# A change to a kernel

A Trainium2 kernel in Tile. Each change is traced through the code before it is run; then its result is given, and at the end why.

## The inputs

The reference program's inputs, by name, type and shape:

~~~text
x: float32 [16, 1024, 128]
adj: float32 [16, 1024, 1024]
nodemask: int32 [16, 1024]
L0_gnn_W_self_w: float32 [128, 128]
L0_gnn_W_self_b: float32 [128]
L0_gnn_W_nb_w: float32 [128, 128]
L0_gnn_W_nb_b: float32 [128]
L0_gnn_A1_w: float32 [256, 128]
L0_gnn_A1_b: float32 [128]
L0_gnn_A2_w: float32 [128, 1]
L0_gnn_A2_b: float32 [1]
L1_gnn_Wr1: float32 [128, 128]
L1_gnn_Wx1: float32 [128, 128]
L1_gnn_b1: float32 [128]
L1_gnn_g1: float32 [128]
L1_gnn_be1: float32 [128]
L1_gnn_Wr2: float32 [128, 128]
L1_gnn_Wx2: float32 [128, 128]
L1_gnn_b2: float32 [128]
L1_gnn_g2: float32 [128]
L1_gnn_be2: float32 [128]
L1_gnn_Wr3: float32 [128, 128]
L1_gnn_Wx3: float32 [128, 128]
L1_gnn_b3: float32 [128]
L1_gnn_g3: float32 [128]
L1_gnn_be3: float32 [128]
L1_gnn_Wl: float32 [384, 128]
L1_gnn_bl: float32 [128]
L2_gnn_W: float32 [128, 128]
L2_gnn_b: float32 [128]
L3_gnn_B: float32 [128, 128]
~~~

## The kernel

This version passes the check below. Parts that the changes do not touch are left out, as marked.

~~~python
from contextlib import ExitStack
import numpy as np
import concourse.bass as bass
import concourse.tile as tile
from concourse import mybir
from concourse._compat import with_exitstack
from concourse.masks import make_identity
F32 = mybir.dt.float32
F32R = mybir.dt.float32r
BF16 = mybir.dt.bfloat16
F16 = mybir.dt.float16
I32 = mybir.dt.int32
# ... lines 13 to 16 left out
PSUM = bass.MemoryType.PSUM
DRAM = bass.MemoryType.DRAM
B, N, F = 16, 1024, 128
P = 128
T = N // P
LN_EPS = 1e-5
# ... lines 23 to 30 left out
class Consts:
    pass
def load_consts(nc, cp, t):
    c = Consts()
# ... lines 35 to 37 left out
    nc.gpsimd.memset(c.eps, LN_EPS)
    c.mhalf = cp.tile([P, T], F32, name="mhalf")
    nc.gpsimd.memset(c.mhalf, -0.5)
    c.half = cp.tile([P, T], F32, name="half")
    nc.gpsimd.memset(c.half, 0.5)
    return c
def layernorm_tail(nc, small, c, z, mv, out):
    ve = small.tile([P, T], F32, name="ve")
    nc.gpsimd.tensor_tensor(ve, mv[:, :, 1], c.eps, ALU.add)
    rstd = small.tile([P, T], F32, name="rstd")
    nc.gpsimd.tensor_tensor(rstd, ve, c.mhalf, ALU.pow)
    for it in range(T):
        nc.vector.tensor_scalar(
            out[:, it, :], z[:, it, :], mv[:, it, 0:1], rstd[:, it : it + 1],
            op0=ALU.subtract, op1=ALU.mult,
        )
def row_stats(nc, small, z, mv, n=P):
    st = small.tile([P, 6], F32, name="st")
    nc.vector.bn_stats(st[:n], z)
    nc.vector.bn_aggr(mv, st[:n])
def load_mask(nc, cp, t):
    mask_i = cp.tile([P, B * T], I32, name="mask_i")
    nc.sync.dma_start(mask_i, t["mask_rows"])
    mf = cp.tile([P, B * T], F32, name="mf")
    nc.vector.tensor_copy(mf, mask_i)
    return mf
NG, W, C = 10, 104, 128
NP = NG * W
E = W + 1
LAST = N - (NG - 1) * W
BANDS = NG // 2
UNITS = NG + 1
CHUNKS = ((0, 4), (4, 8), (8, 11))
# ... lines 71 to 85 stand in the diff
    i = np.arange(P)
    same = i[:, None] == i[None, :]
    upper = i[:, None] < i[None, :]
    rank = np.zeros((P, E), np.float16)
    rank[:W, :W] = upper[:W, :W] + EDGE * same[:W, :W]
    rank[:W, W] = 1
    arrays["k_rank"] = rank
    offs = np.zeros((P, P), np.float16)
    offs[:W] = upper[:W]
    arrays["k_offs"] = offs
# ... lines 96 to 105 stand in the diff
    ep = ctx.enter_context(tc.tile_pool(name="t_e", bufs=1))
    cp = ctx.enter_context(tc.tile_pool(name="t_c", bufs=1))
    lp = ctx.enter_context(tc.tile_pool(name="t_l", bufs=2))
    sm = ctx.enter_context(tc.tile_pool(name="t_s", bufs=4))
    ps_w = ctx.enter_context(tc.tile_pool(name="t_pw", bufs=2, space=PSUM))
    ps_g = ctx.enter_context(tc.tile_pool(name="t_pg", bufs=3, space=PSUM))
    ps_a = ctx.enter_context(tc.tile_pool(name="t_pa", bufs=1, space=PSUM))
    def load(name, shape, dtype=F16):
        w = (cp if name == "k_id" else ep).tile(shape, dtype, name=name)
        nc.sync.dma_start(w, t[name])
        return w
    MT = [ep.tile([P, NG, (NG - 1) * W + P], F16, name=f"mask{i}") for i in range(2)]
    for m in MT:
        nc.gpsimd.memset(m[:W, :, N:], 0.0)
        nc.gpsimd.memset(m[64:W, NG - 1, :N], 0.0)
    QS = [ep.tile([P, UNITS, C], F16, name=f"qs{i}") for i in range(2)]
    for q in QS:
        nc.gpsimd.memset(q[:W, :, W:], 0.0)
# ... lines 124 to 137 stand in the diff
    k_id = load("k_id", [P, W])
    w_a2 = cp.tile([P, F], F32, name="w_a2")
    nc.sync.dma_start(w_a2, row_broadcast(t["L0_gnn_A2_w"], F))
    with tc.tile_pool(name="t_w", bufs=1) as wp:
        def weight(name, src, shape=[P, F]):
            w = wp.tile(shape, F32, name=name)
            nc.sync.dma_start(w, src)
            return w
        wsT = weight("wsT", t["wsT"])
        wnT = weight("wnT", t["wnT"])
        a1_i = weight("a1_i", t["L0_gnn_A1_w"][0:F, :])
        a1_j = weight("a1_j", t["L0_gnn_A1_w"][F : 2 * F, :])
        nc.sync.dma_start(w_all[:, :F], t["L0_gnn_W_nb_w"])
        nc.sync.dma_start(w_all[:, 3 * F :], t["L0_gnn_W_self_w"])
        pw = ps_w.tile([P, 512], F32, name="pw")
        nc.tensor.matmul(pw[:, :F], wsT, a1_i, start=True, stop=True)
        nc.tensor.matmul(pw[:, F : 2 * F], wnT, a1_j, start=True, stop=True)
        nc.scalar.copy(w_all[:, F : 3 * F], pw[:, : 2 * F])
# ... lines 156 to 158 left out
        nc.vector.tensor_copy(bs_all, bs.to_broadcast([P, P]))
        bn_all = wp.tile([P, P], F32, name="bn_all", tag="wnT")
        nc.vector.tensor_copy(bn_all, bn.to_broadcast([P, P]))
# ... lines 162 to 164 left out
        pw = ps_w.tile([P, 512], F32, name="pw")
        nc.tensor.matmul(pw[:, :F], bs_all, a1_i, start=True, stop=False)
        nc.tensor.matmul(pw[:, :F], bn_all, a1_j, start=False, stop=True)
        bias = wp.tile([P, 2, F], F32, name="bias")
        nc.vector.tensor_tensor(bias[:, 0, :], pw[:, :F], a1_b, ALU.add)
        nc.vector.tensor_tensor(bias[:, 1, :], row_s, row_n, ALU.add)
        rows = wp.tile([P, 2, F], F32, name="rows")
        part = wp.tile([P, 2, F], BF16, name="part")
        for k in range(3):
            nc.vector.tensor_copy(part, bias)
            nc.vector.tensor_tensor(bias, bias, part, ALU.subtract)
            if k == 0:
                nc.vector.tensor_scalar(rows, part, c.ident[:, 0:1], None, op0=ALU.mult)
            else:
                nc.vector.scalar_tensor_tensor(
                    rows, part, c.ident[:, k : k + 1], rows, op0=ALU.mult, op1=ALU.add
                )
        nc.vector.tensor_copy(bias3, rows)
    self_edge = cp.tile([P, B, NG], F32, name="self_edge")
    nc.sync.dma_start(self_edge, t["adj_diag"])
    nc.vector.tensor_scalar(self_edge, self_edge, 0.0, None, op0=ALU.is_gt)
    OWN = [ep.tile([P, NG, 2, F + 1], F32, name=f"own{i}") for i in range(2)]
    seen_one_way = cp.tile([P, B * BANDS, 2], F32, name="seen_one_way")
    seen_total = cp.tile([P, B], F32, name="seen_total")
    seen_score = cp.tile([P, B], F32, name="seen_score")
    seen_self = cp.tile([P, B * NG], F32, name="seen_self")
    seen_z = cp.tile([P, B * NG], F32, name="seen_z")
    for s in (seen_one_way, seen_total, seen_score, seen_self):
        nc.vector.memset(s, 0.0)
    nc.vector.memset(seen_z, 1.0)
    S = {}
    PA = [ps_a.tile([P, 512], F32, name=f"pa{k}") for k in range(3)]
    G3, OVER = 3 * (F + 1), 512 - 3 * (F + 1)
    def sums_of(s):
        if s < NG - 1:
# ... lines 200 to 519 stand in the diff
HALF = B // 2
def pattern_constants(arrays):
    i = np.arange(P)
    less = (i[:, None] < i[None, :]).astype(np.float16)
    same = (i[:, None] == i[None, :]).astype(np.float16)
    arrays["q_less"] = less
    arrays["q_slot"] = less - np.float16(1)
    arrays["q_same"] = same
    run = np.ones((P, N), np.float16)
    run[:, :P] = less + same * np.float16(1 + EDGE)
    arrays["q_run"] = run
    node = np.arange(1, N + 1).astype(np.float16)
    arrays["q_node"] = np.ascontiguousarray(np.broadcast_to(node.reshape(T, P).T[:, :, None], (P, T, P)))
    arrays["q_one_up"] = np.ascontiguousarray(np.broadcast_to(node[:P], (P, P)))
def rolling(tasks, most, lag):
    todo, active, ended = list(tasks), [], set()
    while todo or active:
        for task in list(todo):
            name, kind, steps, after = task
            same = [a for a in active if a[1] == kind]
            if len(same) < most[kind] and (not same or same[-1][3] >= lag) and ended.issuperset(after):
                active.append([name, kind, steps, 0])
                todo.remove(task)
        for a in list(active):
            try:
                next(a[2])
                a[3] += 1
            except StopIteration:
                active.remove(a)
                ended.add(a[0])
@with_exitstack
def phase_pattern(ctx, tc, t, c, mask_d, slots_d, x1_d, keep, flags):
# ... lines 552 to 555 left out
    wp = ctx.enter_context(tc.tile_pool(name="q_w", bufs=2))
    sm = ctx.enter_context(tc.tile_pool(name="q_s", bufs=4))
    lp = ctx.enter_context(tc.tile_pool(name="q_l", bufs=1))
    ps_s = ctx.enter_context(tc.tile_pool(name="q_ps", bufs=4, space=PSUM))
    ps_b = ctx.enter_context(tc.tile_pool(name="q_pb", bufs=2, space=PSUM))
    def load(name, shape, dtype=F16):
        w = kp.tile(shape, dtype, name=name)
        nc.sync.dma_start(w, t[name])
        return w
    less = load("q_less", [P, P])
    slot_m = load("q_slot", [P, P])
    same = load("q_same", [P, P])
    run = load("q_run", [P, N])
# ... lines 569 to 579 left out
    base = cp.tile([P, B, T, P], F16, name="base")
    RB = cp.tile([P, B, P], F16, name="rb")
    V = cp.tile([P, B, P], F32, name="v_all")
# ... lines 583 to 596 left out
    def slots(k, chosen, upto):
# ... lines 598 to 602 left out
        oh = wp.tile([P, T, P], F16, name="oh", bufs=3)
# ... lines 604 to 608 left out
    def nodes(k, oh, pc):
# ... lines 610 to 612 left out
        first = float(k % B * N)
# ... lines 614 to 616 left out
    def inner(k0, k1):
        k = slice(k0, k1)
        at = sm.tile([P, k1 - k0], F32, name="at")
# ... lines 620 to 629 left out
    def find(b):
# ... lines 631 to 659 left out
        for last in range(2):
# ... lines 661 to 671 left out
        oh = slots(b, cand, upto)
# ... lines 673 to 689 left out
        pg = ps_b.tile([P, T, P], F32, name="pg", tag="pb")
# ... lines 691 to 711 left out
        junk = sm.tile([P, P], BF16, name="junk_e", bufs=2)
        nc.vector.scalar_tensor_tensor(
            junk, pr[:, :P], num0[:, b : b + 1], half_same, op0=ALU.add, op1=ALU.mult,
            accum_out=early[:, b : b + 1],
# ... lines 716 to 719 left out
        pb = ps_b.tile([P, T, P], F32, name="pt", tag="pb")
# ... lines 721 to 736 left out
        def wide(name, dtype=F16):
# ... lines 738 to 767 left out
        nc.vector.scalar_tensor_tensor(up, rb, EDGE, rm, op0=ALU.is_ge, op1=ALU.is_gt)
        w1, w2 = tiny("w1"), tiny("w2")
        nc.vector.tensor_scalar(w1, h, EDGE, None, op0=ALU.add)
        nc.vector.scalar_tensor_tensor(w2, h, 2.0, big, op0=ALU.mult, op1=ALU.mult)
        nc.vector.tensor_scalar(w2, w2, EDGE, None, op0=ALU.add)
        py = ps_b.tile(shape, F32, name="py", tag="pb")
# ... lines 774 to 778 left out
        nc.vector.scalar_tensor_tensor(low, py, EDGE, y1, op0=ALU.is_ge, op1=ALU.mult)
# ... lines 780 to 789 left out
        own = wide("own")
# ... lines 791 to 804 left out
        pt = ps_b.tile(shape, F32, name="pt", tag="pb")
# ... lines 806 to 822 left out
        nc.scalar.activation(e1, pb, AF.Sign, bias=below[:, b : b + 1], scale=-1.0)
# ... lines 824 to 837 left out
        oh = slots(B + b, lone, upto)
# ... lines 839 to 873 left out
def phase_conv(ctx, tc, t, c, x1_d, x1T_d, slots_d, keep, uT_d):
    nc = tc.nc
    wp = ctx.enter_context(tc.tile_pool(name="b_w", bufs=2))
    cp = ctx.enter_context(tc.tile_pool(name="b_c", bufs=1))
    small = ctx.enter_context(tc.tile_pool(name="b_s", bufs=4))
    ps_q = ctx.enter_context(tc.tile_pool(name="b_pq", bufs=3, space=PSUM))
    ps_t = ctx.enter_context(tc.tile_pool(name="b_pt", bufs=2, space=PSUM))
    SETS = B + 4
    ORDER = [s for g in range(4) for s in (4 * g, 4 * g + 1, B + g, 4 * g + 2, 4 * g + 3)]
# ... lines 883 to 897 left out
        part = wp.tile([P, F], BF16, name="part", bufs=1)
# ... lines 899 to 912 left out
        shift = wp.tile([P, P], F32, name="shift", bufs=1)
        nc.vector.tensor_copy(shift, bn[:, 1:2].to_broadcast([P, P]))
        pt = ps_t.tile([P, 4, P], F32, name="pt")
# ... lines 916 to 918 left out
        pt = ps_t.tile([P, 4, P], F32, name="pt")
# ... lines 920 to 928 left out
    for layer in (1, 2, 3):
# ... lines 930 to 932 left out
        bias = wp.tile([P, F], F32, name="bias")
# ... lines 934 to 943 left out
        bias = spread(bias, "rows")
        if layer == 1:
            bias_u = bias
        H, Q, R, S, U = {}, {}, {}, {}, {}
# ... lines 948 to 963 left out
                    pt = ps_t.tile([P, 4, P], F32, name="pt")
# ... lines 965 to 969 left out
            pq = Q[i] = ps_q.tile([P, T, F], F32, name="pq")
# ... lines 971 to 980 left out
                    pt = ps_t.tile([P, 4, P], F32, name="pt")
# ... lines 982 to 1030 left out
                pt = ps_t.tile([P, 4, P], F32, name="pt")
# ... lines 1032 to 1053 left out
        mv = small.tile([P, 2], F32, name="mv")
# ... lines 1055 to 1064 left out
        sc = small.tile([P, 2], F32, name="sc")
# ... lines 1066 to 1090 left out
def phase_end(ctx, tc, t, c, x1_d, keep, uT_d, ys, out, flags):
# ... lines 1092 to 1094 left out
    wp = ctx.enter_context(tc.tile_pool(name="e_w", bufs=2))
    small = ctx.enter_context(tc.tile_pool(name="e_s", bufs=4))
    ps_p = ctx.enter_context(tc.tile_pool(name="e_pp", bufs=3, space=PSUM))
    ps_g = ctx.enter_context(tc.tile_pool(name="e_pg", bufs=3, space=PSUM))
    ps_t = ctx.enter_context(tc.tile_pool(name="e_pt", bufs=2, space=PSUM))
    S = {}
    def load(b):
        s = S[b] = Consts()
        s.x = wp.tile([P, T, F], F32, name="x", bufs=3)
        nc.sync.dma_start(s.x, x1_d[b].rearrange("(t p) f -> p t f", p=P))
        s.h = []
        for l in range(3):
            hT = wp.tile([P, N], F32, name=f"h{l}")
            nc.sync.dma_start(hT, uT_d[l][b])
            s.h.append(hT)
# ... lines 1110 to 1131 left out
            s.mv = small.tile([P, T, 2], F32, name="mv")
            s.rstd = small.tile([P, T], F32, name="rstd")
# ... lines 1134 to 1136 left out
        ve = small.tile([P, 4], F32, name="ve")
# ... lines 1138 to 1163 left out
            s.xT = wp.tile([P, N], F32, name="xT")
        pt = ps_t.tile([P, 4, P], F32, name="pt")
# ... lines 1166 to 1188 left out
        pg = ps_g.tile([P, F + 1], F32, name="pg")
# ... lines 1190 to 1197 left out
        pg = neighbours(b, it, vals[b % 2], F + 1)
# ... lines 1199 to 1217 left out
        pg = neighbours(b, it, s.v, F)
# ... lines 1219 to 1227 left out
            shift = small.tile([P, 4], F32, name="shift")
# ... lines 1229 to 1231 left out
    def store(b, half):
        s, y = S[b], ys[b % 2]
        for j in range(4):
            it = half * 4 + j
            nc.scalar.activation(
                y[:, it, :], s.x[:, it, :], AF.Identity, scale=s.rstd[:, it : it + 1],
                bias=s.shift[half][:, j : j + 1],
            )
        if half:
            nc.sync.dma_start(out[b].rearrange("(t p) f -> p t f", p=P), y)
    def negative(b, jt):
        junk = wp.tile([P, N], BF16, name="neg", bufs=1)
# ... lines 1244 to 1248 left out
    for half in range(2):
# ... lines 1250 to 1254 left out
    for half in range(2):
        turn(0, half)
    for half in range(2):
# ... lines 1258 to 1312 left out
    lp = ctx.enter_context(tc.tile_pool(name="a_l", bufs=2))
# ... lines 1314 to 1316 left out
    def load(name, src, shape):
        w = cp.tile(shape, F32, name=name)
        nc.sync.dma_start(w, src)
        return w
# ... lines 1321 to 1345 left out
        xT = lp.tile([P, N], F32, name="xT", bufs=1)
# ... lines 1347 to 1352 left out
        for w, bias, w2, bias2, to in (
            (w_self, b_self, a1_i, a1_b, d.aT), (w_nb, b_nb, a1_j, None, d.cT)
        ):
# ... lines 1356 to 1381 left out
        d.mv = lp.tile([P, T, 2], F32, name="mv_rows")
# ... lines 1383 to 1390 left out
        nc.vector.tensor_reduce(nmax, sc, AX.X, ALU.max, negate=True)
# ... lines 1392 to 1394 left out
        nc.scalar.activation(e, sc, AF.Exp, bias=nmax, accum_out=total)
# ... lines 1396 to 1399 left out
        for half in range(2):
# ... lines 1401 to 1425 left out
        xT1 = lp.tile([P, T, P], F32, name="x1T", tag="eT")
        for half in range(2):
# ... lines 1428 to 1433 left out
    for _ in prepare(0):
# ... lines 1435 to 1450 left out
            sc = ps_sc.tile([P, N], F32, name="sc")
# ... lines 1452 to 1473 left out
        for _ in g:
# ... lines 1475 to 1482 left out
    def load(name, src, shape):
        w = cp.tile(shape, F32, name=name)
        nc.sync.dma_start(w, src)
        return w
# ... lines 1487 to 1501 left out
    S = {}
    def build_rows(k, r0):
        if r0 == 0:
            S[k] = dp.tile([P, P, P], U8, name="S")
        ld = dp.tile([P, AC, P], F32, name="adj_seg")
# ... lines 1507 to 1514 left out
        ld = dp.tile([P, CH, P], U8, name="rt_seg")
# ... lines 1516 to 1539 left out
                    pt = ps_d.tile([P, 8, P], BF16, name="pt")
# ... lines 1541 to 1590 left out
    for _ in dilation():
# ... lines 1592 to 1600 left out
    ps_g = ctx.enter_context(tc.tile_pool(name="b_pg", bufs=4, space=PSUM))
# ... lines 1602 to 1614 left out
        bias = wp.tile([P, F], F32, name="bias")
# ... lines 1616 to 1619 left out
                pt = ps_t.tile([P, 4, P], F32, name="pt")
# ... lines 1621 to 1662 left out
                pg = ps_g.tile([P, F + 1], F32, name="pg")
# ... lines 1664 to 1675 left out
                junk = small.tile([P, F], F32, name="junk", bufs=2)
# ... lines 1677 to 1689 left out
        mv = small.tile([P, 2], F32, name="mv")
# ... lines 1691 to 1694 left out
        sc = small.tile([P, 2], F32, name="sc")
# ... lines 1696 to 1708 left out
    ps_g = ctx.enter_context(tc.tile_pool(name="c_pg", bufs=4, space=PSUM))
# ... lines 1710 to 1727 left out
        xT = wp.tile([P, N], F32, name="xT")
        for half in range(2):
            pt = ps_t.tile([P, 4, P], F32, name="pt")
# ... lines 1731 to 1734 left out
    S = {}
# ... lines 1736 to 1751 left out
        mv = small.tile([P, T, 2], F32, name="mv")
# ... lines 1753 to 1768 left out
        xT = turned(s.x)
# ... lines 1770 to 1775 left out
        mv = small.tile([P, T, 2], F32, name="mv")
        for it in range(T):
            pg = ps_g.tile([P, F + 1], F32, name="pg")
# ... lines 1779 to 1794 left out
        xT = turned(s.x)
# ... lines 1796 to 1800 left out
        mv = small.tile([P, T, 2], F32, name="mv")
        for it in range(T):
            pg = ps_g.tile([P, F + 1], F32, name="pg")
# ... lines 1804 to 1841 left out
    x1_d = [dram.tile([N, F], F32, name=f"x1_d{b}") for b in range(B)]
    x1T_d = dram.tile([B, F, N], F32, name="x1T_d")
    mask_d = dram.tile([B, N, N], F16, name="mask_d")
# ... lines 1845 to 1847 left out
    keep.index = cp.tile([P, 2 * B], I32, name="keep_index")
# ... lines 1849 to 1886 left out
    arrays = {k: np.ascontiguousarray(v) for k, v in inputs.items()}
# ... lines 1888 to 1918 left out
~~~

## The check

Each version is built for the chip and then run in the instruction-level simulator with its race detector on. The run must end, and the outputs must be finite and agree with the reference within bounds. A version can fail by a data race, a semaphore race, a deadlock, NaN or inf, wrong values, a read of memory that it has not written, or a refusal by the build. The simulator fills memory that was never written with NaN and refuses most reads of bytes that still belong to an earlier tile. Tile gives a tile its slot at its first write; tiles of one tag take their slots in the order in which the code first writes them, while other ready work may be reordered; a deadlock over slots is found when the kernel is built. The race detector takes semaphore waits and drains, with what follows from them, as order. Queue order serves between TensorE's matmuls and transposes, except in the row-tile case below; on another engine it does not order a compute instruction's write after an earlier compute instruction's read, whatever the distance. It also counts as data races, when nothing orders them, two engines on one PSUM bank and 32-partition quadrant, reads included; two matmuls from different row tiles of one tiling mode into one bank and quadrant; and two Pool instructions in which different Q7 cores both read or both write the same 16 partitions, the cores being counted from each operand's start partition. A wait on an engine's compute instruction covers its earlier compute instructions. Most reads of SBUF or PSUM bytes last written under another tensor's name are refused, padding included.

## Change 1, to the kernel above

~~~diff
--- before.py
+++ after.py
@@ -71,15 +71,6 @@
 EDGE = 256.0
 SCORE_MAX = 60.0
 FLAGS = 11
-def weave(*threads):
-    threads = [[g, n, 0] for g, n in threads if g is not None]
-    while threads:
-        t = min(threads, key=lambda x: x[2] / x[1])
-        try:
-            next(t[0])
-            t[2] += 1
-        except StopIteration:
-            threads.remove(t)
 def band(r):
     return [(i, j) for i in (r, NG - 1 - r) for j in range(i, NG)]
 def constants(arrays):
@@ -96,10 +87,20 @@
     step = (same.astype(np.float16) - (i[:, None] == i[None, :] + 1)).astype(np.float16)
     step[:, W:] = 0
     arrays["k_step"] = step
-    arrays["k_slot"] = np.ascontiguousarray(np.broadcast_to(i, (P, P)).astype(np.float16))
+    arrays["k_next"] = np.ascontiguousarray(np.broadcast_to(i + 1, (P, P)).astype(np.float16))
     arrays["k_slot_edge"] = np.ascontiguousarray(np.broadcast_to(i + EDGE, (P, P)).astype(np.float32))
     arrays["k_id"] = np.ascontiguousarray(np.broadcast_to(i[:W] + 1, (P, W)).astype(np.float16))
     arrays["k_id_col"] = (i[:, None] + 1).astype(np.float16)
+def as_traced(tc, first):
+    last = {}
+    for i in tc.nc.cur_bb.bb.instructions[first:]:
+        if i.engine in last:
+            tc.add_manual_dep(
+                i, last[i.engine].name,
+                mybir.DependencyInfo(mybir.DependencyClass.NoSync, mybir.DependencyReason.DATA),
+                reason="as_traced",
+            )
+        last[i.engine] = i
 @with_exitstack
 def phase_att(ctx, tc, t, c, x1_d, x1T_d, mask_d, flags):
     nc = tc.nc
@@ -124,14 +125,14 @@
     k_rank = load("k_rank", [P, E])
     k_offs = load("k_offs", [P, P])
     k_step = load("k_step", [P, P])
-    k_slot = load("k_slot", [P, C])
+    k_next = load("k_next", [P, C])
     k_slot_edge = load("k_slot_edge", [P, C], F32)
     k_id_col = load("k_id_col", [P, 1])
     w_all = ep.tile([P, 4 * F], F32, name="w_all")
     bias3 = ep.tile([P, 2, F], BF16, name="bias3")
     off_diag = ep.tile([P, W], F16, name="off_diag")
     nc.vector.tensor_scalar(off_diag, c.ident[:, :W], 0.0, None, op0=ALU.is_equal)
-    zeros = ep.tile([P, 512], BF16, name="zeros")
+    zeros = ep.tile([P, P], BF16, name="zeros")
     nc.vector.memset(zeros, 0.0)
     ones = ep.tile([P, W], BF16, name="ones_w")
     nc.vector.memset(ones, 1.0)
@@ -200,320 +201,434 @@
             return ((s // 3, s % 3 * (F + 1), slice(0, F + 1)),)
         return (0, G3, slice(0, OVER)), (1, G3, slice(OVER, F + 1))
     def clear(k):
-        nc.tensor.matmul(PA[k][:W], zeros[:, :W], zeros, start=True, stop=True, skip_group_check=True)
-    def masks(b):
-        mt = MT[b % 2]
-        engine, queue = (nc.gpsimd, nc.sync) if b else (nc.vector, nc.scalar)
-        for s in range(NG):
-            n = W if s < NG - 1 else LAST
-            ld = lp.tile([P, N], F32, name="ld")
-            queue.dma_start(ld[:n], t["adjT"][b, s * W : s * W + n, :])
-            engine.tensor_scalar(mt[:n, s, :N], ld[:n], 0.0, None, op0=ALU.is_gt)
-            d = mt[:n, s, s * W : (s + 1) * W]
-            engine.tensor_tensor(d, d, off_diag[:n], ALU.mult)
-            nc.sync.dma_start(mask_d[b, s * W : s * W + n, :], mt[:n, s, :N])
-            yield
-    def projections(b):
+        nc.tensor.matmul(
+            PA[k][:W].rearrange("p (a f) -> p a f", f=P), zeros[:, :W],
+            zeros.unsqueeze(1).to_broadcast([P, 4, P]), start=True, stop=True, skip_group_check=True,
+        )
+    def load_mask_rows(b, s):
+        n = W if s < NG - 1 else LAST
+        ld = lp.tile([P, N], F32, name="ld")
+        (nc.sync if b else nc.scalar).dma_start(ld[:n], t["adjT"][b, s * W : s * W + n, :])
+        return ld
+    def mask_rows(b, s, ld):
+        mt, n = MT[b % 2], W if s < NG - 1 else LAST
+        engine = nc.gpsimd if b else nc.vector
+        engine.tensor_scalar(mt[:n, s, :N], ld[:n], 0.0, None, op0=ALU.is_gt)
+        d = mt[:n, s, s * W : (s + 1) * W]
+        engine.tensor_tensor(d, d, off_diag[:n], ALU.mult)
+        return lambda: nc.sync.dma_start(mask_d[b, s * W : s * W + n, :], mt[:n, s, :N])
+    def begin(b):
         d = S[b] = Consts()
-        xT = lp.tile([P, NP], F32, name="xT", bufs=1)
-        nc.sync.dma_start(xT, t["xTp"][b])
+        d.xT = lp.tile([P, NP], F32, name="xT", bufs=1)
+        nc.sync.dma_start(d.xT, t["xTp"][b])
         d.parts = {}
         d.own = OWN[b % 2]
         nc.gpsimd.memset(d.own[:W, :, 0, F : F + 1], 1.0)
         d.sc = lp.tile([P, BANDS * UNITS * 2], F32, name="sc")
-        nc.vector.memset(d.sc, 0.0)
+        nc.gpsimd.memset(d.sc, 0.0)
         d.off = lp.tile([P, BANDS * UNITS], F32, name="off")
-        nc.vector.memset(d.off, 0.0)
-        for s in (*range(4, NG), *range(4)):
-            pw = ps_w.tile([P, 512], F32, name="pw")
+        nc.gpsimd.memset(d.off, 0.0)
+    def projection(b, s):
+        d = S[b]
+        def products():
+            pw = d.pw = ps_w.tile([P, 512], F32, name="pw")
             nc.tensor.matmul(
-                pw[:W], xT[:, s * W : (s + 1) * W], w_all, start=True, stop=False, skip_group_check=True
+                pw[:W], d.xT[:, s * W : (s + 1) * W], w_all, start=True, stop=False, skip_group_check=True
             )
             nc.tensor.matmul(
                 pw[:W].rearrange("p (a f) -> p a f", f=F)[:, 1::2, :], ones, bias3, start=False, stop=True,
                 skip_group_check=True,
             )
+        def readers():
+            pw = d.pw
             hi = d.parts[s] = lp.tile([P, 2, 3 * F], F32R, name=f"parts{s}", bufs=1 if s < 4 else 2)
             z = sm.tile([P, F], F32, name="z_self", bufs=2)
             nc.scalar.copy(hi[:W, 0, :], pw[:W, : 3 * F])
+            nc.scalar.copy(z[:W], pw[:W, 2 * F : 3 * F])
             nc.scalar.copy(d.own[:W, s, :, :F], pw[:W].rearrange("p (a f) -> p a f", f=F)[:, ::3, :])
-            nc.scalar.copy(z[:W], pw[:W, 2 * F : 3 * F])
-            yield
             nc.vector.tensor_tensor(hi[:W, 1, :], pw[:W, : 3 * F], hi[:W, 0, :], ALU.subtract)
             nc.vector.tensor_tensor(z[:W], pw[:W, F : 2 * F], z[:W], ALU.add)
             k = b * NG + s
             nc.vector.scalar_tensor_tensor(
                 z[:W], z[:W], 0.0, w_a2[:W], op0=ALU.max, op1=ALU.mult, accum_out=seen_self[:W, k : k + 1]
             )
-            yield
+        return products, readers
+    def self_weight(b):
+        d = S[b]
         d.es = sm.tile([P, NG], F32, name="es", bufs=2)
-        k = slice(b * NG, (b + 1) * NG)
-        nc.scalar.activation(d.es[:W], seen_self[:W, k], AF.Exp)
-        yield
+        nc.scalar.activation(d.es[:W], seen_self[:W, b * NG : (b + 1) * NG], AF.Exp)
         nc.gpsimd.tensor_tensor(d.es[:W], d.es[:W], self_edge[:W, b, :], ALU.mult)
-        yield
-    OH = {}
-    def blocks(b, r):
-        d = S[b]
-        mt = MT[b % 2]
-        todo = band(r)
-        k = b * BANDS + r
-        pw = ps_w.tile([P, 512], F32, name="pw")
-        for n, (i, j) in enumerate(todo):
+    V = {}
+    def pieces():
+        return [(n0, min(4, UNITS - n0)) for n0 in range(0, UNITS, 4)]
+    def block(x):
+        if x not in V and x < B * BANDS:
+            v = V[x] = Consts()
+            v.x = x
+            b, v.r = divmod(x, BANDS)
+            v.d, v.mt, v.q, v.todo = S[b], MT[b % 2], QS[x % 2], band(v.r)
+        return V.get(x)
+    def counts(v, pw):
+        for n, (i, j) in enumerate(v.todo):
             nc.tensor.matmul(
-                pw[:, n : n + 1], mt[:W, j, i * W : i * W + P], k_rank[:W, W : W + 1], start=True, stop=True
+                pw[:, n : n + 1], v.mt[:W, j, i * W : i * W + P], k_rank[:W, W : W + 1], start=True, stop=True
             )
-        cnt = sm.tile([P, UNITS], F16, name="cnt", bufs=2)
-        nc.scalar.copy(cnt[:W], pw[:W, :UNITS])
-        yield
-        nc.tensor.matmul(pw[:, 16 : 16 + UNITS], k_offs[:W], cnt[:W], start=True, stop=True)
-        off = d.off[:E, r * UNITS : (r + 1) * UNITS]
-        nc.scalar.copy(off, pw[:E, 16 : 16 + UNITS])
-        yield
-        g = sm.tile([P, UNITS, C], F16, name="g", bufs=1)
+    def copy_counts(v, pw):
+        v.cnt = sm.tile([P, UNITS], F16, name="cnt", bufs=3)
+        nc.scalar.copy(v.cnt[:W], pw[:W, :UNITS])
+    def offsets(v, pw):
+        nc.tensor.matmul(pw[:, :UNITS], k_offs[:W], v.cnt[:W], start=True, stop=True)
+    def copy_offsets(v, pw):
+        v.off = v.d.off[:E, v.r * UNITS : (v.r + 1) * UNITS]
+        nc.scalar.copy(v.off, pw[:E, :UNITS])
+    def beyond(v, n0, m):
+        if n0 == 0:
+            v.g = sm.tile([P, UNITS, C], F16, name="g", bufs=1)
+        g = v.g[:E, n0 : n0 + m, :]
+        nc.gpsimd.tensor_tensor(
+            g, k_next[:E].unsqueeze(1).to_broadcast([E, m, C]),
+            v.off[:, n0 : n0 + m].unsqueeze(2).to_broadcast([E, m, C]), ALU.subtract,
+        )
+        nc.gpsimd.tensor_scalar(g, g, 1.0, 0.0, op0=ALU.min, op1=ALU.max)
+    def ranks(v, n0, m, pw):
+        pq = pw[:, : 4 * W].rearrange("p (n w) -> p n w", w=W)
+        nc.tensor.matmul(
+            pq[:, :m, :], k_offs[:W], v.cnt[:W, n0 : n0 + m].unsqueeze(2).to_broadcast([W, m, W]),
+            start=True, stop=False,
+        )
+        for n in range(m):
+            i, j = v.todo[n0 + n]
+            nc.tensor.matmul(
+                pq[:, n, :], v.mt[:W, j, i * W : i * W + P], k_rank[:W, :W], start=False, stop=n == m - 1
+            )
+    def copy_ranks(v, n0, m, pw):
+        pq = pw[:, : 4 * W].rearrange("p (n w) -> p n w", w=W)
+        nc.scalar.copy(v.q[:W, n0 : n0 + m, :W], pq[:W, :m, :])
+    def one_way(v, half):
+        i = (v.r, NG - 1 - v.r)[half]
+        at, nb = half * (NG - v.r), NG - i
+        junk = sm.tile([P, NG, W], BF16, name="one_way", bufs=1)
+        nc.vector.scalar_tensor_tensor(
+            junk[:W, :nb, :], v.q[:W, at : at + nb, :W], EDGE,
+            v.mt[:W, i, i * W : NP].rearrange("p (n w) -> p n w", w=W),
+            op0=ALU.is_ge, op1=ALU.not_equal, accum_out=seen_one_way[:W, v.x, half : half + 1],
+        )
+    def steps(v, n0, m, pw):
+        nc.tensor.matmul(
+            pw[:, : m * C].rearrange("p (n c) -> p n c", c=C), k_step[:E], v.g[:E, n0 : n0 + m, :],
+            start=True, stop=True,
+        )
+    def copy_steps(v, n0, m, pw):
+        if n0 == 0:
+            v.o = sm.tile([P, UNITS, 2, C], BF16, name="oh_b", bufs=1)
+        nc.scalar.copy(
+            v.o[:W, n0 : n0 + m, 0, :], pw[:W, : m * C].rearrange("p (n c) -> p n c", c=C)
+        )
+    def others(v, n0, m, pw):
+        for n in range(m):
+            nc.tensor.matmul(
+                pw[:, n * C : (n + 1) * C], v.q[:W, n0 + n, :], v.o[:W, n0 + n, 0, :], start=True, stop=True
+            )
+    def copy_others(v, n0, m, pw):
+        if n0 == 0:
+            v.ends = lp.tile([P, UNITS, 2, C], F32R, name="oh")
         nc.vector.tensor_tensor(
-            g[:E],
-            k_slot[:E].unsqueeze(1).to_broadcast([E, UNITS, C]),
-            off.unsqueeze(2).to_broadcast([E, UNITS, C]),
-            ALU.is_ge,
-        )
-        yield
-        q = QS[k % 2]
-        for n0 in range(0, UNITS, 4):
-            m = min(4, UNITS - n0)
-            pw = ps_w.tile([P, 512], F32, name="pw")
-            pq = pw[:, : 4 * W].rearrange("p (n w) -> p n w", w=W)
-            nc.tensor.matmul(
-                pq[:, :m, :], k_offs[:W], cnt[:W, n0 : n0 + m].unsqueeze(2).to_broadcast([W, m, W]),
-                start=True, stop=False,
-            )
-            for n in range(m):
-                i, j = todo[n0 + n]
-                nc.tensor.matmul(
-                    pq[:, n, :], mt[:W, j, i * W : i * W + P], k_rank[:W, :W], start=False, stop=n == m - 1
-                )
-            nc.scalar.copy(q[:W, n0 : n0 + m, :W], pq[:W, :m, :])
-            yield
-        at = 0
-        for half, i in enumerate((r, NG - 1 - r)):
-            nb = NG - i
-            junk = sm.tile([P, NG, W], BF16, name="one_way", bufs=1)
-            nc.vector.scalar_tensor_tensor(
-                junk[:W, :nb, :], q[:W, at : at + nb, :W], EDGE,
-                mt[:W, i, i * W : NP].rearrange("p (n w) -> p n w", w=W),
-                op0=ALU.is_ge, op1=ALU.not_equal, accum_out=seen_one_way[:W, k, half : half + 1],
-            )
-            at += nb
-            yield
-        o = sm.tile([P, UNITS, 2, C], BF16, name="oh_b", bufs=1)
-        wide = OH[b, r] = Consts()
-        wide.ends = lp.tile([P, UNITS, 2, C], F32R, name="oh")
-        for n0 in range(0, UNITS, 4):
-            m = min(4, UNITS - n0)
-            pw = ps_w.tile([P, 4, C], F32, name="pw")
-            nc.tensor.matmul(pw[:, :m, :], k_step[:E], g[:E, n0 : n0 + m, :], start=True, stop=True)
-            nc.scalar.copy(o[:W, n0 : n0 + m, 0, :], pw[:W, :m, :])
-            yield
-        for n0 in range(0, UNITS, 4):
-            m = min(4, UNITS - n0)
-            pw = ps_w.tile([P, 4, C], F32, name="pw")
-            for n in range(m):
-                nc.tensor.matmul(pw[:, n, :], q[:W, n0 + n, :], o[:W, n0 + n, 0, :], start=True, stop=True)
-            nc.vector.tensor_tensor(
-                o[:W, n0 : n0 + m, 1, :], pw[:W, :m, :],
-                k_slot_edge[:W].unsqueeze(1).to_broadcast([W, m, C]), ALU.is_equal,
-            )
-            nc.scalar.copy(wide.ends[:W, n0 : n0 + m], o[:W, n0 : n0 + m])
-            yield
-        pw = ps_w.tile([P, 512], F32, name="pw")
+            v.o[:W, n0 : n0 + m, 1, :], pw[:W, : m * C].rearrange("p (n c) -> p n c", c=C),
+            k_slot_edge[:W].unsqueeze(1).to_broadcast([W, m, C]), ALU.is_equal,
+        )
+        nc.scalar.copy(v.ends[:W, n0 : n0 + m], v.o[:W, n0 : n0 + m])
+    def numbers(v, pw):
         for n in range(UNITS):
             for e in range(2):
                 nc.tensor.matmul(
-                    pw[:, 2 * n + e : 2 * n + e + 1], o[:W, n, e, :], k_id_col[:W], start=True, stop=True
-                )
-            if n % 4 == 3:
-                yield
-        wide.ids = sm.tile([P, 2 * UNITS], F16, name="ids", bufs=3)
-        nc.scalar.copy(wide.ids, pw[:, : 2 * UNITS])
-        yield
+                    pw[:, 2 * n + e : 2 * n + e + 1], v.o[:W, n, e, :], k_id_col[:W], start=True, stop=True
+                )
+    def copy_numbers(v, pw):
+        v.ids = sm.tile([P, 2 * UNITS], F16, name="ids", bufs=3)
+        nc.scalar.copy(v.ids, pw[:, : 2 * UNITS])
+    def bank_job(*parts):
+        bank = []
+        def products():
+            bank.append(ps_w.tile([P, 512], F32, name="pw"))
+            for f, g, args, at in parts:
+                f(*args, bank[0][:, at:])
+        def readers():
+            for f, g, args, at in parts:
+                g(*args, bank[0][:, at:])
+        return products, readers
+    def block_job(x, s):
+        if s < 6:
+            v = block(x + 1)
+            f, g = ((steps, copy_steps), (others, copy_others))[s // 3]
+            return [bank_job((f, g, (v, *pieces()[s % 3]), 0))] if v else []
+        v, w, z = block(x + 2), block(x + 3), block(x + 1)
+        parts = []
+        if v:
+            parts.append((ranks, copy_ranks, (v, *pieces()[s - 8]), 0))
+        if s == 8 and w:
+            parts.append((counts, copy_counts, (w,), 4 * W))
+        if s == 10 and w:
+            parts.append((offsets, copy_offsets, (w,), 4 * W))
+        if s == 10 and z:
+            parts.append((numbers, copy_numbers, (z,), 4 * W + 16))
+        return [bank_job(*parts)] if parts else []
     def reversed_parts(x, step=1):
         return bass.AP(
             tensor=x.tensor, offset=x.offset + 2 * F, ap=[list(x.ap[0]), [-F * step, 4 - step], [1, F]]
         )
-    G = {}
-    def gather(b, r, lo, hi):
-        d = S[b]
-        wide = OH[b, r]
-        todo = band(r)
+    G, WE = {}, {}
+    def numbered(b, r, lo, hi):
         n = 2 * (hi - lo)
-        we = lp.tile([P, 8, W], F32, name="we")
+        we = WE[b, r, lo] = lp.tile([P, 8, W], F32, name="we")
         nc.vector.tensor_tensor(
             we[:, :n, :], k_id.unsqueeze(1).to_broadcast([P, n, W]),
-            wide.ids[:, 2 * lo : 2 * hi].unsqueeze(2).to_broadcast([P, n, W]), ALU.is_equal,
-        )
-        hg = lp.tile([P, 4, 2, F + 1], F32, name="hg", bufs=3)
-        G[b, r, lo] = we, hg
-        for u in range(lo, hi):
-            i, j = todo[u]
-            own, other = wide.ends[:W, u, 0, :], wide.ends[:W, u, 1, :]
-            pg = ps_g.tile([P, 4, F], F32, name="pg")
-            flat = pg.rearrange("p a f -> p (a f)")
-            ways = 2 if j > i else 1
-            first, step = (0, 1) if ways == 2 else (F, 2)
-            for p in range(2):
+            V[b * BANDS + r].ids[:, 2 * lo : 2 * hi].unsqueeze(2).to_broadcast([P, n, W]), ALU.is_equal,
+        )
+    def gather(b, r, u):
+        d, wide = S[b], V[b * BANDS + r]
+        i, j = band(r)[u]
+        own, other = wide.ends[:W, u, 0, :], wide.ends[:W, u, 1, :]
+        pg = ps_g.tile([P, 4, F], F32, name="pg")
+        flat = pg.rearrange("p a f -> p (a f)")
+        ways = 2 if j > i else 1
+        first, step = (0, 1) if ways == 2 else (F, 2)
+        for p in range(2):
+            nc.tensor.matmul(
+                flat[:, first : 3 * F], own, d.parts[i][:W, p, first:], start=p == 0, stop=False,
+                skip_group_check=True,
+            )
+        for p in range(2):
+            nc.tensor.matmul(
+                pg[:, 1::step, :], other, reversed_parts(d.parts[j][:W, p, :], step), start=False,
+                stop=p == 1, skip_group_check=True,
+            )
+        return pg, ways
+    def weigh(b, r, u, pg, ways):
+        d = S[b]
+        hg = G[b, r, u] = lp.tile([P, 2, F + 1], F32, name="hg", bufs=9)
+        at = (r * UNITS + u) * 2
+        for e in range(ways):
+            junk = sm.tile([P, F], BF16, name="junk", bufs=2)
+            nc.vector.scalar_tensor_tensor(
+                junk, pg[:, 1 + e, :], 0.0, w_a2, op0=ALU.max, op1=ALU.mult,
+                accum_out=d.sc[:, at + e : at + e + 1],
+            )
+        nc.scalar.activation(hg[:, :ways, F], d.sc[:, at : at + ways], AF.Exp)
+        for e in range(ways):
+            nc.scalar.activation(hg[:, e, :F], pg[:, 3 - 3 * e, :], AF.Copy, scale=hg[:, e, F : F + 1])
+    def scatter(b, r, u):
+        hg, lo = G.pop((b, r, u)), min(u // 4, len(CHUNKS) - 1) * 4
+        we = WE[b, r, lo]
+        i, j = band(r)[u]
+        for e, s in enumerate((i, j)[: 2 if j > i else 1]):
+            for bank, at, part in sums_of(s):
                 nc.tensor.matmul(
-                    flat[:, first : 3 * F], own, d.parts[i][:W, p, first:], start=p == 0, stop=False,
-                    skip_group_check=True,
-                )
-            for p in range(2):
-                nc.tensor.matmul(
-                    pg[:, 1::step, :], other, reversed_parts(d.parts[j][:W, p, :], step), start=False,
-                    stop=p == 1, skip_group_check=True,
-                )
-            at = (r * UNITS + u) * 2
-            for e in range(ways):
-                junk = sm.tile([P, F], F32, name="junk", bufs=2)
-                nc.vector.scalar_tensor_tensor(
-                    junk, pg[:, 1 + e, :], 0.0, w_a2, op0=ALU.max, op1=ALU.mult,
-                    accum_out=d.sc[:, at + e : at + e + 1],
-                )
-            nc.scalar.activation(hg[:, u - lo, :ways, F], d.sc[:, at : at + ways], AF.Exp)
-            for e in range(ways):
-                nc.scalar.activation(
-                    hg[:, u - lo, e, :F], pg[:, 3 - 3 * e, :], AF.Copy, scale=hg[:, u - lo, e, F : F + 1]
-                )
-            yield
-    def scatter(b, r, lo, hi):
-        we, hg = G.pop((b, r, lo))
-        todo = band(r)
-        for u in range(lo, hi):
-            i, j = todo[u]
-            for e, s in enumerate((i, j)[: 2 if j > i else 1]):
-                for bank, at, part in sums_of(s):
-                    nc.tensor.matmul(
-                        PA[bank][:W, at : at + part.stop - part.start], we[:, 2 * (u - lo) + e, :],
-                        hg[:, u - lo, e, part], start=False, stop=True, skip_group_check=True,
+                    PA[bank][:W, at : at + part.stop - part.start], we[:, 2 * (u - lo) + e, :],
+                    hg[:, e, part], start=False, stop=True, skip_group_check=True,
+                )
+    def collect(b, k):
+        d = S[b]
+        for s in (*range(3 * k, 3 * k + 3), NG - 1):
+            for bank, at, part in sums_of(s):
+                if bank == k:
+                    nc.vector.scalar_tensor_tensor(
+                        d.own[:W, s, 0, part], d.own[:W, s, 0, part], d.es[:W, s : s + 1],
+                        PA[k][:W, at : at + part.stop - part.start], op0=ALU.mult, op1=ALU.add,
                     )
-            yield
-        if hi == UNITS:
-            OH.pop((b, r))
-    def collect(b):
+        if b + 1 < B:
+            clear(k)
+    def end_load(b):
         d = S[b]
         d.x = lp.tile([P, NG, F], F32, name="x_rows", bufs=1)
         nc.sync.dma_start(d.x[:W], t["xp"][b].rearrange("(s p) f -> p s f", p=W))
-        for k in range(3):
-            for s in (*range(3 * k, 3 * k + 3), NG - 1):
-                for bank, at, part in sums_of(s):
-                    if bank == k:
-                        nc.vector.scalar_tensor_tensor(
-                            d.own[:W, s, 0, part], d.own[:W, s, 0, part], d.es[:W, s : s + 1],
-                            PA[k][:W, at : at + part.stop - part.start], op0=ALU.mult, op1=ALU.add,
-                        )
-            if b + 1 < B:
-                clear(k)
-            yield
-    def finish(b):
-        d = S.pop(b)
-        x, h = d.x, d.own[:, :, 0, :]
-        k = slice(b * NG, (b + 1) * NG)
-        nc.vector.tensor_copy(seen_z[:W, k], h[:W, :, F])
-        rz = sm.tile([P, NG], F32, name="rz", bufs=2)
-        nc.vector.tensor_scalar(rz[:W], h[:W, :, F], 1e-20, None, op0=ALU.max)
-        nc.vector.reciprocal(rz[:W], rz[:W])
-        yield
-        mv = sm.tile([P, NG, 2], F32, name="mv", bufs=2)
-        rstd = sm.tile([P, NG], F32, name="rstd", bufs=2)
-        shift = sm.tile([P, NG], F32, name="shift", bufs=2)
-        for s in (*range(4, NG), *range(4)):
-            nc.vector.scalar_tensor_tensor(
-                h[:W, s, :F], h[:W, s, :F], rz[:W, s : s + 1], d.own[:W, s, 1, :F], op0=ALU.mult, op1=ALU.add
-            )
-            if s % 2:
-                yield
-            nc.vector.scalar_tensor_tensor(
-                x[:W, s, :], h[:W, s, :F], 0.0, x[:W, s, :], op0=ALU.max, op1=ALU.add
-            )
-            row_stats(nc, sm, x[:W, s, :], mv[:W, s, :], W)
-            yield
+    def end_seen(b):
+        d = S[b]
         nc.vector.tensor_reduce(seen_total[:, b : b + 1], d.off, AX.X, ALU.max)
         nc.vector.tensor_reduce(seen_score[:, b : b + 1], d.sc, AX.X, ALU.max)
+    def end_divide(b):
+        d = S[b]
+        h, k = d.own[:, :, 0, :], slice(b * NG, (b + 1) * NG)
+        d.rz = sm.tile([P, NG], F32, name="rz", bufs=2)
+        d.mv = sm.tile([P, NG, 2], F32, name="mv", bufs=2)
+        d.rstd = sm.tile([P, NG], F32, name="rstd", bufs=2)
+        d.shift = sm.tile([P, NG], F32, name="shift", bufs=2)
+        nc.vector.tensor_copy(seen_z[:W, k], h[:W, :, F])
+        nc.vector.tensor_scalar(d.rz[:W], h[:W, :, F], 1e-20, None, op0=ALU.max)
+        nc.vector.reciprocal(d.rz[:W], d.rz[:W])
+    def end_group(b, s):
+        d = S[b]
+        x, h = d.x[:W, s, :], d.own[:W, s, 0, :F]
+        nc.vector.scalar_tensor_tensor(
+            h, h, d.rz[:W, s : s + 1], d.own[:W, s, 1, :F], op0=ALU.mult, op1=ALU.add
+        )
+        nc.vector.scalar_tensor_tensor(x, h, 0.0, x, op0=ALU.max, op1=ALU.add)
+        row_stats(nc, sm, x, d.mv[:W, s, :], W)
+    def end_root(b, lo=0, hi=NG):
+        d, s = S[b], slice(lo, hi)
         ve = sm.tile([P, NG], F32, name="ve", bufs=2)
-        nc.gpsimd.tensor_scalar(ve[:W], mv[:W, :, 1], LN_EPS, None, op0=ALU.add)
-        nc.gpsimd.tensor_tensor(rstd[:W], ve[:W], c.mhalf[:W, 0:1].to_broadcast([W, NG]), ALU.pow)
-        nc.gpsimd.tensor_tensor(shift[:W], mv[:W, :, 0], rstd[:W], ALU.mult)
-        nc.gpsimd.tensor_scalar(shift[:W], shift[:W], -1.0, None, op0=ALU.mult)
-        for _ in range(8 if b + 1 < B else 0):
-            yield
-        for s in range(NG):
-            nc.scalar.activation(
-                x[:W, s, :], x[:W, s, :], AF.Identity, scale=rstd[:W, s : s + 1], bias=shift[:W, s : s + 1]
-            )
-            yield
-        m = (NG - 1) * W
-        nc.gpsimd.dma_start(x1_d[b][:m].rearrange("(s p) f -> p s f", p=W), x[:W, : NG - 1, :])
-        nc.gpsimd.dma_start(x1_d[b][m:], x[:LAST, NG - 1, :])
-        for s0 in range(0, NG, 4):
-            m = min(4, NG - s0)
-            pw = ps_w.tile([P, 512], F32, name="pw")
+        nc.gpsimd.tensor_scalar(ve[:W, s], d.mv[:W, s, 1], LN_EPS, None, op0=ALU.add)
+        nc.gpsimd.tensor_tensor(
+            d.rstd[:W, s], ve[:W, s], c.mhalf[:W, 0:1].to_broadcast([W, hi - lo]), ALU.pow
+        )
+        nc.gpsimd.tensor_tensor(d.shift[:W, s], d.mv[:W, s, 0], d.rstd[:W, s], ALU.mult)
+        nc.gpsimd.tensor_scalar(d.shift[:W, s], d.shift[:W, s], -1.0, None, op0=ALU.mult)
+    def end_norm(b, s):
+        d = S[b]
+        x = d.x[:W, s, :]
+        nc.scalar.activation(x, x, AF.Identity, scale=d.rstd[:W, s : s + 1], bias=d.shift[:W, s : s + 1])
+    def end_store(b):
+        x, m = S[b].x, (NG - 1) * W
+        nc.sync.dma_start(x1_d[b][:m].rearrange("(s p) f -> p s f", p=W), x[:W, : NG - 1, :])
+        nc.sync.dma_start(x1_d[b][m:], x[:LAST, NG - 1, :])
+    def end_turn(b, s0):
+        x, m = S[b].x, min(4, NG - s0)
+        d = S[b]
+        def products():
+            pw = d.pt = ps_w.tile([P, 512], F32, name="pw")
             for s in range(m):
                 nc.tensor.transpose(pw[:, s * W : (s + 1) * W], x[:W, s0 + s, :], c.ident[:W, :W])
-            x1T = lp.tile([P, 4 * W], F32, name="x1T")
-            nc.scalar.copy(x1T[:, : m * W], pw[:, : m * W])
+        def readers():
+            x1T = d.x1T = lp.tile([P, 4 * W], F32, name="x1T")
+            nc.scalar.copy(x1T[:, : m * W], d.pt[:, : m * W])
+        def store():
             n = min(N - s0 * W, m * W)
-            nc.gpsimd.dma_start(x1T_d[b][:, s0 * W : s0 * W + n], x1T[:, :n])
-            yield
-            yield
+            nc.sync.dma_start(x1T_d[b][:, s0 * W : s0 * W + n], d.x1T[:, :n])
+        return products, readers, store
     for k in range(3):
         clear(k)
-    weave((masks(0), 1), (projections(0), 2))
-    weave((blocks(0, 0), 1))
-    todo = [(b, r, *ch) for b in range(B) for r in range(BANDS) for ch in CHUNKS]
-    PER = BANDS * len(CHUNKS)
-    fin = nxt = None
-    for k, (b, r, lo, hi) in enumerate(todo):
-        at = k % PER
-        if at == 0 and b + 1 < B:
-            side, parts = masks(b + 1), projections(b + 1)
-        if lo == 0 and k + 3 < len(todo):
-            nxt = blocks(*todo[k + 3][:2])
-        threads = [(gather(b, r, lo, hi), hi - lo)]
-        if k:
-            add, n = scatter(*todo[k - 1]), todo[k - 1][3] - todo[k - 1][2]
-            if b and at == 1:
-                add, n = after(collect(b - 1), add), n + 3
-            threads.append((add, n))
+    begin(0)
+    for s in range(NG):
+        mask_rows(0, s, load_mask_rows(0, s))()
+        for f in projection(0, s):
+            f()
+    self_weight(0)
+    def run(*parts):
+        for f in bank_job(*parts):
+            f()
+    for x in range(3):
+        v = block(x)
+        run((counts, copy_counts, (v,), 0))
+        run((offsets, copy_offsets, (v,), 0))
+        if x == 2:
+            break
+        for n0, m in pieces():
+            beyond(v, n0, m)
+        for n0, m in pieces():
+            run((ranks, copy_ranks, (v, n0, m), 0))
+        if x == 1:
+            continue
+        for f, g in ((steps, copy_steps), (others, copy_others)):
+            for n0, m in pieces():
+                run((f, g, (v, n0, m), 0))
+        run((numbers, copy_numbers, (v,), 0))
+        for half in range(2):
+            one_way(v, half)
+    first = len(nc.cur_bb.bb.instructions)
+    ORDER = (*range(4, NG), *range(4))
+    SLOTS = BANDS * UNITS
+    END_GROUP = (6, 7, 10, 11, 16, 17, 21, 22, 27, 28)
+    owed, read, later = [], [], {}
+    ld = {}
+    def do(at, f, *args):
+        later.setdefault(at, []).append((f, args))
+    def mask_step(b, s):
+        store = mask_rows(b, s, ld.pop((b, s)))
+        do(at + 3, store)
+    for b in range(1, B):
+        base = (b - 2) * SLOTS + 40
+        for s in range(NG):
+            when = base + 4 * s if b > 1 else 3 * s
+            do(max(when - 3, 0), lambda b, s: ld.update({(b, s): load_mask_rows(b, s)}), b, s)
+            do(when, mask_step, b, s)
+    for at in range(B * SLOTS):
+        b, n = divmod(at, SLOTS)
+        r, u = divmod(n, UNITS)
+        x = at // UNITS
+        for f in read:
+            f()
+        for f, args in later.pop(at, []):
+            f(*args)
+        jobs, read = [], []
+        if u in (6, 7):
+            if b + 1 < B:
+                jobs.append(projection(b + 1, ORDER[2 * r + u - 6]))
+        else:
+            jobs += block_job(x, u)
+        v = block(x + 1)
+        if v and u in (2, 4):
+            one_way(v, u == 4)
+        v = block(x + 2)
+        if v and u in (4, 6, 8):
+            beyond(v, *pieces()[u // 2 - 2])
         if b + 1 < B:
-            if at < 12:
-                threads.append((take(side, 1), 1))
-            if at >= 3:
-                threads.append((take(parts, 2), 2))
-        if nxt is not None:
-            threads.append((take(nxt, 7 if lo < 8 else 99), 7))
-        if fin is not None:
-            threads.append((take(fin, 4), 4))
-        weave(*threads)
-        if b and at == 1:
-            fin = finish(b - 1)
-    weave((scatter(*todo[-1]), 1))
-    for g in (fin, collect(B - 1), finish(B - 1)):
-        for _ in g:
-            pass
+            if n == 5:
+                begin(b + 1)
+            if n == 53:
+                do(at + 1, self_weight, b + 1)
+        if b:
+            if n == 0:
+                end_load(b - 1)
+            if 3 <= n < 6:
+                collect(b - 1, n - 3)
+            if n == 4:
+                end_seen(b - 1)
+            if n == 6:
+                end_divide(b - 1)
+            if n in END_GROUP:
+                end_group(b - 1, ORDER[END_GROUP.index(n)])
+            if n == 30:
+                end_root(b - 1)
+            if 33 <= n < 33 + NG:
+                end_norm(b - 1, n - 33)
+            if n == 45:
+                end_store(b - 1)
+            if n in (46, 48, 50):
+                *job, store = end_turn(b - 1, 2 * (n - 46))
+                jobs.append(job)
+                do(at + 4, store)
+        pg = gather(b, r, u)
+        for f, g in jobs:
+            f()
+            read.append(g)
+        if u in (1, 3, 9):
+            lo = {1: 0, 3: 4, 9: 8}[u]
+            numbered(b, r, lo, dict(CHUNKS)[lo])
+        weigh(b, r, u, *pg)
+        owed.append((b, r, u))
+        if not (b and n in (3, 4, 5)):
+            for _ in range(2 if len(owed) > 4 else 1):
+                if len(owed) > 3:
+                    scatter(*owed.pop(0))
+    as_traced(tc, first)
+    for f in read:
+        f()
+    b = B - 1
+    for k in sorted(later):
+        for f, args in later[k]:
+            f(*args)
+    for x in owed:
+        scatter(*x)
+    end_load(b)
+    for k in range(3):
+        collect(b, k)
+    end_seen(b)
+    end_divide(b)
+    for lo in (0, 5):
+        for s in range(lo, lo + 5):
+            end_group(b, s)
+        end_root(b, lo, lo + 5)
+        for s in range(lo, lo + 5):
+            end_norm(b, s)
+    end_store(b)
+    for s0 in range(0, NG, 4):
+        for f in end_turn(b, s0):
+            f()
     for k, (s, limit, op) in enumerate((
         (seen_one_way.rearrange("p a b -> p (a b)"), 0.0, ALU.is_gt), (seen_total, float(C), ALU.is_gt),
         (seen_score, SCORE_MAX, ALU.is_gt), (seen_self, SCORE_MAX, ALU.is_gt), (seen_z, 1e-20, ALU.is_lt),
     )):
         nc.vector.tensor_scalar(s, s, limit, None, op0=op)
         nc.vector.tensor_reduce(flags[:, k : k + 1], s, AX.X, ALU.max)
-def after(*gens):
-    for g in gens:
-        yield from g
-def take(g, n):
-    for _ in range(n):
-        try:
-            next(g)
-        except StopIteration:
-            return
-        yield
 KEEP = 10
 ROUNDS = 5
 GROUPS = ((0, 6), (6, 12), (12, 16))
~~~

### Trace

1. The hunks, in order.
 - `weave` goes, and `after`/`take` at the end go with it.
 - `k_slot` becomes `k_next` (i+1). `as_traced` adds NoSync edges per engine.
 - `zeros` shrinks from [P,512] to [P,P]; `clear` broadcasts it to [P,4,P] into PA[k].
 - The generators `masks`, `projections`, `blocks`, `gather`, `scatter`, `collect` and `finish` become functions: `load_mask_rows`/`mask_rows` (tag ld, MT), `begin` (xT, sc, off, OWN), `projection` (pw, parts, z_self, OWN), block steps (pw, cnt bufs 3, g, QS, oh_b, oh, ids), `numbered` (we), `gather` (pg), `weigh` (hg bufs 9, [P,2,F+1]), `collect`, and `end_*` (x_rows, rz, mv, rstd, shift, pw, x1T).
 - A new main loop runs 55 slots per batch. Readers of a pw bank run one slot later, and `later` holds postponed calls.

2. `clear`: the output is PA[k][:W] seen as 4 x 128 = 512 columns, one bank. The moving operand is [P,4,P] with step 0 and the stationary operand is `zeros[:, :W]`. Shapes agree and every byte was memset. Closed.

3. Are pw banks (bufs=2) over-subscribed? Slot n=46 has u=2, so `block_job` gives one bank and `end_turn` a second. The slot starts with `for f in read: f()`, which traces the readers of slot 45 first. Two banks are live, and slot 47 reads both before its own job. At s=8 a bank holds ranks in 4*104=416 columns and counts at 416..426; at s=10 it holds ranks in 312, offsets at 416..426 and numbers at 432..453. All lie below 512, and ranks finish before the later start=True matmuls, so cleared bits cost nothing. PSUM totals 2+3+3 = 8 banks. Closed.

4. Can `we` (bufs=2) deadlock? New tiles come at u=1, 3, 9. The tile at u=3 needs the previous block's lo=8 tile, read by scatters u=8..10. `owed` keeps three entries, so slot 2 scatters the entry three back, u=10 of the previous block. It is traced before slot 3. With the pause at n=3,4,5, `owed` reaches 7 at n=6, then 2 pops per slot leave 3 after n=8, with entries 0..5 scattered; the u=9 tile needs entries 0..3. At most 7 `hg` are live, against 9. Closed by those counts.

5. Block buffers. g of x+2 is first written at u=4 of block x, after `steps` of x+1 at u=0..2. `oh_b` of x+1 is last read by `numbers` at u=10, and the next is written at the following u=1. QS[x%2] is rewritten for x+2 from u=9 on; its readers for x ran in period x-1 (u=2..5). ids come at the start of u=0 and `numbered` reads them at u=1. All ordered in the trace, and Tile adds the waits.

6. Masks. For b=1 the rows are made at 0,3,..,27; for later b the last is at n=21 of the batch before. `counts` for the new batch start at r=2, u=8, n=30. MT's old contents are last read by `one_way` at n=37, and rewriting begins at n=40. Closed.

7. OWN has two buffers. Does `begin(b + 1)` at n=5 meet batch b-1, which shares OWN[(b+1)%2]? `nc.gpsimd.memset(d.own[:W, :, 0, F : F + 1], 1.0)` is traced at n=5, before `collect(b - 1, 2)` in that slot and before `end_divide(b - 1)` at n=6, which reads `h[:W, :, F]`. Banks 0 and 1 were collected at n=3 and 4: groups 0..5, plus column 128 of group 9 (OVER = 512-387 = 125, so bank 1 carries columns 125..128). Their denominators are overwritten by 1.0. Tile orders the accesses, so there is no race, but the divisions use 1. Finite wrong values follow for batches 0..13.

8. The `end_group`/`projection` pairs on OWN: `end_group` takes s=4 at n=6, and the projection reader for s=4 writes at n=7; s=5 goes at n=7 and 8. Ordered. parts0..3 (bufs 1) are rewritten from n=40 on, after bands 0..3 used them as needed: parts 0 and 1 are last read in r=0 and r=1, parts 2 and 3 by r=3, rewritten in r=4. Closed.

9. `end_turn`: which tile does each postponed store take? `readers` does `d = S[b]` state: `x1T = d.x1T = lp.tile(...)`. `store` reads `d.x1T[:, :n]` when called, at `do(at + 4, store)`. For batch b-1:
 - n=46 (s0=0): reader at 47, sets d.x1T to tile 0; store at 50.
 - n=48 (s0=4): reader at 49, sets d.x1T to tile 1; store at 52.
 - n=50 (s0=8): reader at 51, sets d.x1T to tile 2; store at 54.
 
 So at slot 50 the store for s0=0 finds tile 1; at slot 52 the store for s0=4 finds tile 2; at 54 the store for s0=8 finds tile 2 too.

10. Sizes of those reads. The store at slot 50 moves n = min(1024, 416) = 416 columns of tile 1, all written (m=4), but the wrong groups. The store at slot 52 has n = min(1024-416, 4*104) = 416 columns. Tile 2 was made with s0=8, m = min(4, 10-8) = 2, and `nc.scalar.copy(x1T[:, : m * W], ...)` wrote only 208 columns. Columns 208..415 of tile 2 were never written under that tile. With bufs=2, the third tile of a batch lands on a slot whose rest carries an earlier tile's bytes. The DMA at slot 52 of batch b=1 reads them. No line between 51 and 52 writes them, and `as_traced` does not alter which tile the closure names.

11. Does `pt` share the fault? `d.pt` is set at n and read at n+1, while the next `end_turn` comes at n+2. It keeps its tile. The epilogue for b=15 runs products, readers and store in turn, so it is right there.

12. Remaining: the x_rows tile (bufs 1) is reloaded at n=0, after the transposes at n=50. sc/off (bufs 2) are reallocated at n=5, after `end_seen` at n=4. `beyond` on Pool reads SBUF only (k_next, d.off); off rows :E are written by `copy_offsets`. All operands are legal for Pool. No slot wait points at a later-traced access, so no deadlock is seen.

13. Weighing. Two certain faults stand: the overwritten denominators (finite, visible only at comparison) and the late-bound `d.x1T`, whose second store reads 208 columns that its tile never wrote. The latter stops the run at the first batch end, ahead of any comparison. The forecast is a refused read of bytes that still belong to an earlier x1T tile.

Verdict before the run: it reads memory that it has not written, or goes out of bounds (chance of passing: 3 in 100).

### Result

The version read memory that it had not written, or went out of bounds.

~~~text
RuntimeError: Attempt to read data for sbuf tensor x1T_3592 (id: 585) accessed memory that's potentially conflicting with
  - x1T_3477 (line 491, id: 565)
~~~

## Trying a fix

Steps 9 and 10 found this fault: `x1T_3592` is the third tile of a batch, read past its 208 written columns, and `x1T_3477` (line 491), likely tile 0, held that slot before. Each turn needs its own holder. Step 7's `OWN` memset is mended too: it must follow `end_divide`.

~~~diff
--- before.py
+++ after.py
@@ -224,5 +224,4 @@
         d.parts = {}
         d.own = OWN[b % 2]
-        nc.gpsimd.memset(d.own[:W, :, 0, F : F + 1], 1.0)
         d.sc = lp.tile([P, BANDS * UNITS * 2], F32, name="sc")
         nc.gpsimd.memset(d.sc, 0.0)
@@ -256,4 +255,5 @@
     def self_weight(b):
         d = S[b]
+        nc.gpsimd.memset(d.own[:W, :, 0, F : F + 1], 1.0)
         d.es = sm.tile([P, NG], F32, name="es", bufs=2)
         nc.scalar.activation(d.es[:W], seen_self[:W, b * NG : (b + 1) * NG], AF.Exp)
@@ -483,5 +483,5 @@
     def end_turn(b, s0):
         x, m = S[b].x, min(4, NG - s0)
-        d = S[b]
+        d = Consts()
         def products():
             pw = d.pt = ps_w.tile([P, 512], F32, name="pw")
~~~

Each store now names the tile of its own turn. Tile 0 is stored at slot 50, before tile 2 is first written at 51, so two buffers suffice. The ones are written at n=54, after `end_divide` at n=6 and before the next batch's `collect` at n=3. No space is added. What remains is a fault hidden behind the early stop, in the last batches or in the epilogue; the counts and orders recounted there hold. Chance of passing: 85 in 100.

The patched version passed the check.

The run confirms that the patched version passes the whole check; it was not run on a chip. The patch cures both faults and keeps the postponed stores. The `OWN` hunk was not tested alone, so its need rests on the code.

## Why change 1 failed

The deciding rule is the check's: most reads of SBUF or PSUM bytes last written under another tile's name are refused, and the postponed store's read of `x1T` is one of them. Before the change, `x1T` was a local name whose DMA followed in the same trip.

The second fault falls under another rule: Tile keeps overlapping accesses in the order traced, so a write placed too early is no race but gives wrong values. In the kernel before the change, `projections(b + 1)` started at `at` = 3, after `finish(b - 1)` had read the denominators at `at` = 2.

By the code, a chip would be harmed (not run): for batches 0 to 14, in `x1T_d` the columns of groups 0 to 3 receive groups 4 to 7, and those of groups 4 to 7 receive groups 8 and 9 and then 208 stale columns.

The trace in hindsight. Steps 9 and 10 decided it; the slots, 416 and 208 recount correctly. Step 7's second fault also stands by the code, for batches 0 to 13. The failing run stopped before any comparison, so its effect was never seen in a result. The patched version lacks it: the memset leaves `begin` for `self_weight`, traced at n = 54, long after `end_divide(b - 1)` at n = 6. The first result settles the `x1T` doubt only; the pass covers both mends together.

To carry over. When a loop body is split into postponed closures, check for each name that a late closure reads through a shared object whether another call rebinds it before the closure runs, and compare the size that closure moves with what the later tile wrote. For a buffer that alternates between batches, check also that its refill is traced after the last read of the old contents.
